# A change to a kernel

A Trainium2 kernel in raw Bass. Each change is traced through the code before it is run; then its result is given, and at the end why.

## The inputs

From the reference program:

~~~python
kernel_name = 'mk_gnn_preln_d4_gnn_r8_d1b5dc'
~~~

The reference program's inputs, by name, type and shape:

~~~text
x: float32 [384, 1024]
src: int32 [6144]
dst: int32 [6144]
edge_type_5: int32 [6144]
edge_type_8: int32 [6144]
edge_weight: float32 [6144]
L0_gnn_edge_type_weights: float32 [4]
L0_gnn_wq: float32 [1024, 1024]
L0_gnn_bq: float32 [1024]
L0_gnn_wk: float32 [1024, 1024]
L0_gnn_bk: float32 [1024]
L0_gnn_wv: float32 [1024, 1024]
L0_gnn_bv: float32 [1024]
L0_gnn_wiq: float32 [1024, 1024]
L0_gnn_biq: float32 [1024]
L0_gnn_wik: float32 [1024, 1024]
L0_gnn_bik: float32 [1024]
L0_gnn_wiv: float32 [1024, 1024]
L0_gnn_biv: float32 [1024]
L0_gnn_wo: float32 [1024, 1024]
L0_gnn_bo: float32 [1024]
L1_gnn_weight: float32 [8, 1024, 1024]
L1_gnn_root: float32 [1024, 1024]
L1_gnn_bias: float32 [1024]
L1_gnn_w_gate: float32 [2048, 1024]
L1_gnn_b_gate: float32 [1024]
L2_gnn_W_self0: float32 [1024, 1024]
L2_gnn_W_neigh0: float32 [1024, 1024]
L2_gnn_b0: float32 [1024]
L2_gnn_W_self1: float32 [1024, 1024]
L2_gnn_W_neigh1: float32 [1024, 1024]
L2_gnn_b1: float32 [1024]
L3_gnn_bias: float32 [1024]
~~~

## The kernel

This version passes the check below. Parts that the changes do not touch are left out, as marked.

~~~python
from contextlib import ExitStack
import concourse.bass as bass
from concourse import mybir
ALU = mybir.AluOpType
ACT = mybir.ActivationFunctionType
AX = mybir.AxisListType
F32 = mybir.dt.float32
F32R = mybir.dt.float32r
I32 = mybir.dt.int32
P = 128
RING = 4
EPS = 1e-5
MASKED = -1e30
def need(eng, sem, value):
    if not (isinstance(value, int) and value <= 0):
        eng.wait_ge(sem, value)
class Chain:
    def __init__(self, eng, sem):
        self.eng, self.sem, self.n = eng, sem, 0
    def __call__(self, instruction):
        self.n = self.n + 1
        instruction.then_inc(self.sem, 1)
        self.eng.wait_ge(self.sem, self.n)
def build(nc, x, src, dst, et5, et8, ew, etw, wq, bq, wk, bk, wv, bv, wiq, biq, wik, bik, wiv, biv,
          wo, bo, rel_w, root, bias1, w_gate, b_gate, w_self0, w_neigh0, b0, w_self1, w_neigh1, b1,
          bias3, out):
    N, D = x.shape
    E = src.shape[0]
    R = rel_w.shape[0]
    H = 16
    DH = D // H
    NT = N // P
    KT = D // P
    EC = E // P
    HALF = D // 2
# ... lines 36 to 41 stand in the diff
    with ctx:
        def sb(name, shape, dt, scope=ctx):
            return scope.enter_context(nc.sbuf_tensor(name, shape, dt))
        def sem(name):
            return ctx.enter_context(nc.semaphore(name))
        xres = sb("xres", [P, NT, D], F32)
        ident = sb("ident", [P, P], F32)
        ones_r = sb("ones_r", [P, P], F32R)
        total_r = sb("total_r", [P, NT, N], F32R)
# ... lines 51 to 62 stand in the diff
        met = sb("met", [P, 2, EC], F32)
        moved = sb("moved", [P, 3, EC], F32)
        picked = sb("picked", [P, 3, CHUNKS], F32)
        edge_val = sb("edge_val", [P, EC], F32)
        type_val = sb("type_val", [P, EC], F32)
        weight_sum = sb("weight_sum", [P, EC], F32)
        cell = sb("cell", [P, 3, EC], I32)
        brow = sb("brow", [P, D], F32)
        bcol = sb("bcol", [P, 7 * KT], F32)
        b_in = sb("b_in", [7 * KT, P], F32)
# ... lines 73 to 75 left out
        rstd = sb("rstd", [P, NT, 1], F32)
        shift = sb("shift", [P, NT, 1], F32)
# ... lines 78 to 86 left out
        with ExitStack() as scope:
            sb("left_over", [P, (3 * 2 * KT * N - NT * D)], F32, scope)
            h0 = sb("h0", [P, NT, D], F32, scope)
            e_in = sb("e_in", [EC, 4, P], I32, scope)
            e_row = sb("e_row", [EC, 4, P], F32, scope)
        with ExitStack() as scope:
            acts = sb("acts", [P, 4, 2, KT, N], F32R, scope)
# ... lines 94 to 119 left out
        rows_d = nc.dram_tensor("rows_d", (2, E), F32, kind="Internal").ap()
        mask_d = nc.dram_tensor("mask_d", (N * N + P, 1), F32, kind="Internal").ap()
        count_d = nc.dram_tensor("count_d", (R * N * N + P, 1), F32, kind="Internal").ap()
        weight_d = nc.dram_tensor("weight_d", (N * N + P, 1), F32, kind="Internal").ap()
        def plane(table, r):
            return table[r * N * N:(r + 1) * N * N, 0].rearrange("(t p n) -> p t n", p=P, n=N)
        ps = ctx.enter_context(nc.psum_tensor("ps", [P, 8, 512], F32))
# ... lines 127 to 134 stand in the diff
            v_turned v_hi v_lo
            q_cleared scores_ready scores_read exp_ready sum_inverted
# ... lines 137 to 140 left out
            mid_ready x_based x_done w3_hi w3_lo out_based out_psum out_done
            vec_chain pool_chain sum_ready inv_made held_vec held_pool""".split()
# ... lines 143 to 150 stand in the diff
        T_REL = T_ROOT + KT
        T_GX = T_REL + R * KT
# ... lines 153 to 157 left out
        T_END = T_N1 + KT
        W_CREDIT = RING
# ... lines 160 to 168 stand in the diff
        def use_of_slot(g, j):
            return (g * (KT // RING) + (j // RING + 1)) * 16 + (PIECES - 1) * 16 * (T_WO // RING)
        def use_in_pieces(g, j):
            return (g * (KT // RING) + (j // RING + 1)) * 16 * PIECES
        def hold(eng):
            eng.sem_inc(S["held_vec"] if eng is nc.vector else S["held_pool"], 1)
        def exists(i, o):
            return not isinstance(i, int) or i * 4 + o < H
        def is_head(i, o, n):
            return isinstance(i, int) and i * 4 + o == n
# ... lines 179 to 201 stand in the diff
                    sp_.wait_ge(S["total_made"], NT + (r - 1) * NT)
                sp_.dma_start(rel_r[:, r % 2, :, :].bitcast(F32), plane(count_d, r)).then_inc(rel_in[r % 2], 16)
            def load(t0, rows_of, n):
# ... lines 205 to 216 left out
                else:
                    with sp_.Fori(0, n) as i:
# ... lines 219 to 221 left out
            def load_in_pieces(g, of_tile, before):
                for j in range(KT):
                    before(g * KT + j)
                    need(sp_, S["tile_turned"], g * KT + j - RING + 1)
                    for b in range(PIECES):
                        sp_.dma_start(raw[j % RING][32 * b:32 * b + 32, :].rearrange("o (c f) -> o c f", c=4),
# ... lines 228 to 249 stand in the diff
                load_in_pieces(g + 3, w.rearrange("(j c o) (b f) -> j b o c f", j=KT, c=4, b=PIECES), tables)
            load(T_WO, rows(wo), 1)
            sp_.wait_ge(S["mask_scattered"], 16 * EC)
            sp_.dma_start(mask[:, :, :], plane(mask_d, 0)).then_inc(S["mask_in"], 16)
            def stage_q(i, o):
                r0 = DH * (o % 2)
                need(sp_, S["scores_ready"], (i * 4 + (o - 1)) * NT)
                sp_.dma_start(q_st[r0:r0 + DH, :, o % 2, :].bitcast(F32),
                              acts[r0:r0 + DH, 0, :, i * 2 + o // 2, :].bitcast(F32))\
# ... lines 259 to 279 left out
            sp_.wait_ge(S["counts_added"], 16 * EC)
# ... lines 281 to 298 left out
            sp_.wait_ge(S["weights_added"], 16 * EC)
            sp_.dma_start(sparse_w[:, :, :], plane(weight_d, 0)).then_inc(S["weight_in"], 16)
# ... lines 301 to 312 left out
        def _(pe):
            pe.wait_ge(S["ident_made"], 2)
            pe.wait_ge(S["edge_rows"], 1)
            for f in range(4):
# ... lines 317 to 323 stand in the diff
                    mm = pe.transpose(ps[:, 6 + y % 2, P * nt:P * nt + P],
                                      source[:, nt, P * f:P * f + P], ident[:, :])
                mm.then_inc(S["turned"], 1)
            def turn_weight(g, j):
# ... lines 328 to 330 left out
                for k in range(KT):
                    mm = pe.transpose(ps[:, 4 - 2 * (j % 2) + k // 4, P * (k % 4):P * (k % 4) + P],
                                      raw[j % RING][:, P * k:P * k + P], ident[:, :])
                mm.then_inc(S["weight_turned"], 1)
            def column_tile(g, j, a):
                pe.wait_ge(S["w_lo"], g * KT + (j + 1))
                i = 0
                for k in range(KT):
                    for stationary, moving in ((whi, 0), (whi, 1), (wlo, 0)):
                        mm = pe.matmul(ps[:, j % 2, 0:N], stationary[j % RING][:, k, :],
# ... lines 341 to 351 stand in the diff
                        turn_weight(g + 1, j + 2 - KT)
                    pe.wait_ge(S["out_lo"], g * KT + (j - 1 + O_CREDIT))
                    column_tile(g, j, a)
            with pe.Fori(0, 3) as g:
                eight_tiles(g, 0)
            with pe.Fori(3, 5) as g:
                eight_tiles(g, g - 2)
            eight_tiles(5, 3, True)
            def turn_v(m):
                for s in range(2):
                    need(pe, (S["v_hi"], S["v_lo"])[s], m)
                    for f in range(KT):
                        mm = pe.transpose(ps[:, 4 + 2 * s + f // 4, P * (f % 4):P * (f % 4) + P],
                                          acts[:, 2, s, f, P * m:P * m + P].bitcast(F32), ident[:, :])
                    mm.then_inc(S["v_turned"], 1)
            def scores(i, o):
                pe.wait_ge(q_staged[o % 2], i * 32 + 16 * (o // 2 + 1))
                for nt in range(NT):
                    need(pe, S["scores_read"], (i * 4 + (o - 1)) * NT + (nt + 1))
                    for n, (a, c) in enumerate(((0, 0), (0, 1), (1, 0))):
                        mm = pe.matmul(ps[:, nt, 0:N], q_st[:, a, o % 2, P * nt:P * nt + P],
                                       acts[:, 1, c, i * 2 + o // 2, :], start=n == 0, stop=n == 2)
                    mm.then_inc(S["scores_ready"], 1)
            def turn_probs(i, o):
                pe.wait_ge(S["probs_by_pool"], (i * 4 + (o + 1)) * (NT - 1))
                pe.wait_ge(S["probs_by_vec"], i * 4 + (o + 1))
                for m in range(NT):
                    need(pe, S["pt_lo"], (i * 4 + (o - 1)) * NT + (m + 1))
                    for nt in range(NT):
                        mm = pe.transpose(ps[:, NT + m, P * nt:P * nt + P],
                                          sc[:, o % 2, nt, P * m:P * m + P], ident[:, :])
                    mm.then_inc(S["probs_turned"], 1)
            def weigh_values(i, o):
# ... lines 385 to 389 left out
                for m in range(NT):
                    for a, c in ((0, 0), (0, 1), (1, 0)):
                        mm = pe.matmul(ps[:, 6 + o % 2, 0:N], v_st[:, o // 2 % 2, a, m, :],
# ... lines 393 to 418 left out
            def turn_y(j):
                pe.wait_ge(S["y_evacuated"], j + 1)
                need(pe, S["y_added"], j - 1)
                for nt in range(NT):
                    mm = pe.transpose(ps[:, 6 + j % 2, P * nt:P * nt + P],
# ... lines 424 to 433 left out
            def row_tile(t, slot, stationary, k, nt, first=False, last=False):
                for a, weight in ((0, whi_row), (0, wlo_row), (1, whi_row)):
                    for f in range(2):
                        mm = pe.matmul(ps[:, 2 * nt + f, :], stationary[a][:, k, P * nt:P * nt + P],
# ... lines 438 to 466 left out
            def sum_edges(q, edges, k):
# ... lines 468 to 470 left out
                for s in range(NT):
                    for a in range(2):
                        mm = pe.matmul(ps[:, 7 - k % 2, 0:N], h_row[a][:, s, P * k:P * k + P],
# ... lines 474 to 534 left out
            for k in range(KT):
                pe.wait_ge(S["turn_lo"], Y_U + k + 1)
# ... lines 537 to 546 left out
            pe.wait_ge(S["h_ready"], H_ALL[4])
            pe.wait_ge(S["agg_read"], (KT + 1) * (R + 2))
            for f in range(NT):
                turn(Y_H3 + f, h, f)
            pe.wait_ge(S["turn_lo"], Y_H3 + NT)
            pe.wait_ge(S["w3_lo"], 1)
            for nt in range(NT):
                i = 0
                for k in range(NT):
                    for a, w in ((0, 0), (0, 1), (1, 0)):
                        mm = pe.matmul(ps[:, nt, 0:N], h_t[a][:, k, P * nt:P * nt + P], w3[w][:, k, :],
                                       start=i == 0, stop=i == 3 * NT - 1)
                        i += 1
# ... lines 560 to 573 stand in the diff
            def norm_relu(n, nt, target, parts):
                act.wait_ge(S["shift_ready"], NT * n + nt + 1)
                for part in parts:
                    act.activation(target[:, nt, part], xres[:, nt, part], ACT.Relu, bias=shift[:, nt, :],
                                   scale=rstd[:, nt, :]).then_inc(S["h_ready"], 1)
            def turned_high(y, target):
                act.wait_ge(S["turned"], y + 1)
                act.activation(target, ps[:, 6 + y % 2, 0:N], ACT.Copy).then_inc(S["turn_hi"], 1)
            def layer_norm(n, target, parts, y0=None):
                norm_std(n, 0)
                norm_relu(n, 0, target, parts[:1])
                norm_std(n, 1)
                norm_std(n, 2)
                for nt in range(1, NT):
                    norm_relu(n, nt, target, parts[:1])
                if len(parts) > 1:
                    norm_relu(n, 0, target, parts[1:])
                    turned_high(y0, h_t[0][:, 0, :])
# ... lines 592 to 613 stand in the diff
                act.activation(whi[j % RING][:, :, :].rearrange("p f (c o) -> p f c o", c=4), wt_tiles[j % 2],
                               ACT.Copy).then_inc(S["w_hi"], 1)
            def column_high(g, j):
# ... lines 617 to 619 left out
                act.activation(whi[j % RING][:, :, :],
                               ps[:, b:b + 2, :].rearrange("p b (k n) -> p (b k) n", n=P), ACT.Copy)\
                   .then_inc(S["w_hi"], 1)
            def row_high(t, slot, use):
                act.wait_ge(raw_in[slot], use)
                act.wait_ge(S["w_used"], t + 1)
# ... lines 626 to 634 stand in the diff
                    if last and j >= KT - 2:
# ... lines 636 to 639 left out
                    act.activation(acts[:, a, 0, j, :], ps[:, j % 2, 0:N], ACT.Identity,
                                   bias=bcol[:, bass.ds(g * KT + j, 1)]).then_inc(S["out_hi"], 1)
            with act.Fori(0, 3) as g:
                eight_tiles(g, g + 1)
            with act.Fori(3, 5) as g:
                eight_tiles(g, g - 3)
            eight_tiles(5, 2, True)
            def exps(i, o):
                for nt in range(NT):
                    act.wait_ge(S["scores_read"], (i * 4 + o) * NT + (nt + 1))
                    act.activation(sc[:, o % 2, nt, :], sc[:, o % 2, nt, :], ACT.Exp, scale=-1.0,
                                   bias=nmax[:, o % 2, nt:nt + 1],
                                   accum_out=rsum[:, o % 2, nt:nt + 1]).then_inc(S["exp_ready"], 1)
            def head(i, o):
                for m in range(NT):
                    act.wait_ge(S["probs_turned"], (i * 4 + o) * NT + (m + 1))
                    act.wait_ge(S["pv_done"], i * 4 + (o - 1 + PV_CREDIT))
                    act.activation(pt[0][:, o % 2, m, :], ps[:, NT + m, 0:N], ACT.Copy).then_inc(S["pt_hi"], 1)
# ... lines 658 to 681 left out
            for j in range(KT):
# ... lines 683 to 688 left out
                act.activation(y_t[:, j % 2, :], ps[:, j % 2, 0:N], ACT.Identity,
                               bias=bcol[:, T_WO + j:T_WO + j + 1]).then_inc(S["y_evacuated"], 1)
# ... lines 691 to 736 left out
            for k in range(KT):
                row_high_at(T_GU + k + 2)
                if k < NT:
                    act.wait_ge(S["turned"], Y_U + KT)
# ... lines 741 to 745 left out
            for nt in range(NT):
                for f in range(2):
                    half = slice(HALF * f, HALF * f + HALF)
                    act.wait_ge(S["mid_ready"], 2 * nt + f + 1)
                    act.activation(h[:, nt, half], h[:, nt, half], ACT.Relu).then_inc(S["h_ready"], 1)
# ... lines 751 to 755 left out
            act.activation(w3[0][:, :, :], sparse_w[:, :, :], ACT.Copy).then_inc(S["w3_hi"], 1)
            relation(R + 1, T_N1, True)
            bias_row(bias3, "x_based", NT)
            layer_norm(3, h, [slice(0, N)])
            for f in range(NT):
                turned_high(Y_H3 + f, h_t[0][:, f, :])
        @block.vector
        def _(dve):
            link = Chain(dve, S["vec_chain"])
            dve.sem_inc(S["w_used"], W_CREDIT)
            dve.sem_inc(S["out_lo"], O_CREDIT)
            dve.sem_inc(S["head_lo"], O_CREDIT)
            dve.sem_inc(S["pv_done"], PV_CREDIT)
            dve.sem_inc(S["mean_lo"], 1)
# ... lines 770 to 783 stand in the diff
            dve.tensor_tensor(sp[:, 2, :], etw_b[:, :], sp[:, 1, :], ALU.max).then_inc(S["sp_max"], 1)
            def half_stats(nt, f):
                dve.bn_stats(stats[:, nt, f, :], xres[:, nt, HALF * f:HALF * f + HALF]).then_inc(S["half_stats_made"], 1)
# ... lines 787 to 793 left out
            def norm_shift(n, nt):
                dve.wait_ge(S["std_ready"], NT * n + nt + 1)
                link(dve.reciprocal(rstd[:, nt, :], std[:, nt, :]))
                dve.scalar_tensor_tensor(shift[:, nt, :], mv[:, nt, 0:1], -1.0, rstd[:, nt, :], ALU.mult, ALU.mult)\
                   .then_inc(S["shift_ready"], 1)
            def layer_norm(n, complete):
                complete(0, lambda: None)
                complete(1, lambda: norm_shift(n, 0))
# ... lines 802 to 844 stand in the diff
            def turn_tile(g, j):
                need(dve, S["w_lo"], g * KT + (j - 1))
                dve.wait_ge(raw_in[j % RING], use_in_pieces(g, j))
                dve.transpose(wt[j % 2], raw[j % RING][:, :]).then_inc(S["tile_turned"], 1)
            def tile_low(g, j):
                dve.wait_ge(S["w_hi"], g * KT + (j + 1))
                dve.tensor_tensor(wlo[j % RING][:, :, :].rearrange("p f (c o) -> p f c o", c=4), wt_tiles[j % 2],
                                  whi[j % RING][:, :, :].bitcast(F32).rearrange("p f (c o) -> p f c o", c=4),
                                  ALU.subtract).then_inc(S["w_lo"], 1)
            def column_low(g, j):
                dve.wait_ge(S["w_hi"], g * KT + (j + 1))
                b = 4 - 2 * (j % 2)
# ... lines 857 to 870 stand in the diff
                   .then_inc(S["w_lo"], 1)
            def eight_tiles(g, a, last=False):
                for j in range(KT):
                    if not last or j + 3 < KT:
                        turn_tile(g, j + 3)
                    if last and j >= KT - 2:
# ... lines 877 to 884 stand in the diff
                       .then_inc(S["out_lo"], 1)
# ... lines 886 to 888 left out
            def score_max(i, o):
                for nt in range(NT):
                    dve.wait_ge(S["scores_ready"], (i * 4 + o) * NT + (nt + 1))
                    need(dve, S["probs_turned"], (i * 4 + (o - 1)) * NT)
                    hold(dve)
                    dve.tensor_tensor_reduce(sc[:, o % 2, nt, :], ps[:, nt, 0:N], mask[:, nt, :], -SCALE, 3e38,
                                             ALU.add, ALU.min, nmax[:, o % 2, nt:nt + 1]).then_inc(S["scores_read"], 1)
# ... lines 896 to 898 left out
            def normalise(i, o):
                invert_sum(i, o, NT - 1)
                dve.wait_ge(S["sum_inverted"], (i * 4 + (o + 1)) * NT)
                dve.tensor_scalar(sc[:, o % 2, NT - 1, :], sc[:, o % 2, NT - 1, :], rinv[:, o % 2, NT - 1:NT],
                                  None, ALU.mult).then_inc(S["probs_by_vec"], 1)
            def head(i, o):
                for m in range(NT):
# ... lines 906 to 911 left out
                    dve.tensor_tensor(pt[1][:, o % 2, m, :], ps[:, NT + m, 0:N], pt[0][:, o % 2, m, :].bitcast(F32),
                                      ALU.subtract).then_inc(S["pt_lo"], 1)
# ... lines 914 to 927 left out
            for m in range(NT):
                dve.wait_ge(S["v_turned"], 2 * m + 2)
                dve.tensor_copy(v_rows[:, 1, m, :], ps[:, 6:8, :].rearrange("p b n -> p (b n)")).then_inc(S["v_lo"], 1)
# ... lines 931 to 935 left out
            with dve.Fori(0, 3) as i:
# ... lines 937 to 941 left out
            def add_y(j):
                dve.wait_ge(S["y_turned"], j + 1)
# ... lines 944 to 950 stand in the diff
                else:
# ... lines 952 to 959 left out
            def read_sums(q, k):
                dve.wait_ge(S["agg_ready"], q * (KT + 1) + (k + 2))
                need(dve, S["mean_lo"], q * KT + k)
                dve.tensor_tensor(mean_f[:, k % 2, :], ps[:, 7 - k % 2, 0:N], inv[:, :], ALU.mult)\
                   .then_inc(S["agg_read"], 1)
            def read_counts(q):
                dve.wait_ge(S["agg_ready"], q * (KT + 1) + 1)
                dve.tensor_scalar(cnt[:, :], ps[:, 6, 0:N], 1.0, None, ALU.max).then_inc(S["agg_read"], 1)
# ... lines 968 to 970 left out
            def own_product(n, t0, q):
                for k in range(KT):
                    row_low(t0 + k + 2, (k + 2) % RING)
                    if k + 2 < KT:
                        turned_low((Y_H1, Y_H2, Y_MID)[n] + k + 2, h_t[1][:, k + 2, :], h_t[0][:, k + 2, :])
                read_counts(q)
                read_sums(q, 0)
# ... lines 978 to 992 stand in the diff
                        row_low(t0 + (k + 2), (k + 2) % RING)
                    if k < KT - 1:
                        read_sums(q, k + 1)
                    if i is not None and k < CHUNKS:
# ... lines 997 to 1086 left out
            for nt in range(NT):
                dve.wait_ge(S["out_psum"], nt + 1)
                dve.wait_ge(S["out_based"], nt + 1)
                dve.tensor_tensor(u[:, nt, 0:N], u[:, nt, 0:N], ps[:, nt, 0:N], ALU.add).then_inc(S["out_done"], 1)
        @block.gpsimd
        def _(pool):
            link = Chain(pool, S["pool_chain"])
            pool.memset(ident[:, :], 0.0).then_inc(S["ident_made"], 1)
            pool.wait_ge(S["ident_made"], 1)
            pool.affine_select(out=ident[:, :], in_=ident[:, :], compare_op=ALU.not_equal, fill=1.0, base=0,
                               pattern=[[-1, P]], channel_multiplier=1).then_inc(S["ident_made"], 1)
            pool.memset(total_r[:, :, :].bitcast(F32), 0.0).then_inc(S["zeros_made"], 1)
            pool.memset(order[:, :], 1.0).then_inc(S["order_made"], 1)
            pool.wait_ge(S["order_made"], 1)
# ... lines 1101 to 1136 stand in the diff
            for o in range(2):
                for a in range(2):
# ... lines 1139 to 1160 stand in the diff
                    pool.tensor_tensor(h_row[1][:, nt, :], h[:, nt, :], h_row[0][:, nt, :].bitcast(F32), ALU.subtract)\
                        .then_inc(S["row_lo"], 1)
            def mean_low(q, k):
                pool.wait_ge(S["mean_hi"], q * KT + (k + 1))
                pool.tensor_tensor(mean[1][:, k % 2, :], mean_f[:, k % 2, :], mean[0][:, k % 2, :].bitcast(F32),
                                   ALU.subtract).then_inc(S["mean_lo"], 1)
            def count_in(r, nt):
# ... lines 1168 to 1170 left out
                    pool.wait_ge(S["total_made"], NT)
                pool.wait_ge(rel_in[r % 2], 16 * (r // 2 + 1))
# ... lines 1173 to 1178 stand in the diff
                                        weight_sum[:, c:c + 1], None, compute_op=ALU.add)\
                    .then_inc(S["weights_added"], 16)
            row_parts(0)
            for nt in range(NT):
                pool.sem_inc(S["total_made"], 1)
# ... lines 1184 to 1196 left out
            for nt in range(NT):
# ... lines 1198 to 1200 left out
                pool.tensor_tensor(xres[:, nt, :], xres[:, nt, :], h[:, nt, :], ALU.add).then_inc(S["gate_sum"], 1)
            pool.wait_ge(S["gate_sum"], NT)
            for nt in range(NT - 1):
                pool.wait_ge(S["gate_product"], 2 * nt + 2)
                pool.tensor_tensor(xres[:, nt, :], xres[:, nt, :], h[:, nt, :], ALU.add).then_inc(S["x_gated"], 1)
# ... lines 1206 to 1210 left out
            for nt in range(NT):
                pool.tensor_tensor(xres[:, nt, :], xres[:, nt, :], brow[:, :], ALU.add).then_inc(S["x_based"], 1)
# ... lines 1213 to 1240 left out
~~~

## The check

Each version is built for the chip and then run in the instruction-level simulator with its race detector on. The run must end, and the outputs must be finite and agree with the reference within bounds. A version can fail by a data race, a semaphore race, a deadlock, NaN or inf, wrong values, a read of memory that it has not written, or a refusal by the build. The simulator fills memory that was never written with NaN and refuses most reads of bytes that still belong to an earlier tile.

## Change 1, to the kernel above

~~~diff
--- before.py
+++ after.py
@@ -36,6 +36,7 @@
     SCALE = float(DH) ** -0.5
     CHUNKS = EC // R
     LATER = 8.0 * P
+    LAG = 30
     assert N == NT * P and D == KT * P and E == EC * P and DH == 64 and EC == R * CHUNKS
     PIECES = P // 32
     ctx = ExitStack()
@@ -51,12 +52,11 @@
         sparse_w = sb("sparse_w", [P, NT, N], F32)
         mask = sb("mask", [P, NT, N], F32)
         rel_r = sb("rel_r", [P, 2, NT, N], F32R)
-        rows_b = sb("rows_b", [P, 2, 2, CHUNKS * P], F32)
+        rows_b = sb("rows_b", [P, RING, CHUNKS * P], F32)
         e_col = sb("e_col", [P, 4, EC], F32)
         spare_i = sb("spare_i", [P, 2], I32)
         etw_b = sb("etw_b", [P, 4], F32)
         sp = sb("sp", [P, 6, 4], F32)
-        diag = sb("diag", [P, P], F32)
         spare = sb("spare", [P, 2], F32)
         order = sb("order", [P, P], F32)
         same = sb("same", [P, 2, P], F32)
@@ -127,8 +127,9 @@
         names = """x_in edges_in etw_in bcol_in brow_in out_stored
             rows_stored mask_based tables_zeroed weights_zeroed mask_in weight_in mask_scattered counts_added weights_added
             ident_made order_made spare_made zeros_made ones_made mask_base_made
-            key_made edge_rows edges_turned edge_cols edges_moved met_made rows_free picks_made cells_made
+            key_made edge_rows edges_turned edge_cols edges_moved met_made rows_free
             sp_max sp_exp sp_ln sp_made type_val_made weight_sums total_made
+            start_turned start_hi start_lo bcol_made
             half_stats_made var_ready std_ready shift_ready h_ready
             turned turn_hi turn_lo
             tile_turned weight_turned w_hi w_lo w_used out_hi out_lo
@@ -143,8 +144,9 @@
         S = {n: sem(n) for n in names}
         raw_in = [sem(f"raw_in{i}") for i in range(RING)]
         q_staged = [sem(f"q_staged_{s}") for s in ("even", "odd")]
-        rows_in = [sem(f"rows_in{i}") for i in range(2)]
+        rows_in = [sem(f"rows_in{i}") for i in range(RING)]
         rel_in = [sem(f"rel_in{i}") for i in range(2)]
+        x_part = [sem(f"x_part{nt}") for nt in range(NT)]
         v_staged = [sem(f"v_staged_{s}") for s in ("even", "odd")]
         T_WO = 6 * KT
         T_ROOT = 7 * KT
@@ -160,9 +162,10 @@
         O_CREDIT = 2
         PV_CREDIT = 3
         S_CREDIT = 2
-        Y_H0, Y_H1 = 0, KT
-        Y_U, Y_H2 = 2 * KT, 3 * KT
-        Y_MID, Y_H3 = 4 * KT, 5 * KT
+        Y_H1, Y_U, Y_H2, Y_MID, Y_H3 = (KT * n for n in range(5))
+        START = ((0, 0, KT), (1, 0, KT), (2, 0, KT // 2), (2, KT // 2, KT))
+        def start_block(nt, k0, k1):
+            return ps[:, 2 + 2 * nt + k0 // 4:2 + 2 * nt + k1 // 4, :].rearrange("p b (k n) -> p (b k) n", n=P)
         H_FIRST = (3, 7, 13, 21, 25)
         H_ALL = (4, 10, 16, 22, 25)
         KEY, REL_KEY, KEY_T, TYPE = range(4)
@@ -179,23 +182,23 @@
         block = ctx.enter_context(nc.Block())
         @block.sync
         def _(sp_):
-            for f, field in enumerate((src, dst, et8, et5)):
+            x_rows = x.rearrange("(t p) d -> p t d", p=P)
+            sp_.dma_start(xres[:, 0, :], x_rows[:, 0, :]).then_inc(x_part[0], 16)
+            for f, field in enumerate((src, dst)):
                 sp_.dma_start(e_in[:, f, :], field.rearrange("(c p) -> c p", p=P)).then_inc(S["edges_in"], 16)
-            sp_.dma_start(xres[:, :, :], x.rearrange("(t p) d -> p t d", p=P)).then_inc(S["x_in"], 16)
-            def key_rows(piece):
-                need(sp_, S["rows_free"], piece - 1)
-                for f in range(2):
-                    sp_.dma_start(rows_b[:, piece % 2, f, :],
-                                  rows_d[f, piece * CHUNKS * P:(piece + 1) * CHUNKS * P].partition_broadcast(P))\
-                       .then_inc(rows_in[piece % 2], 16)
-            def weight_rows(piece):
-                sp_.wait_ge(S["rows_free"], R + piece - 1)
-                sp_.dma_start(rows_b[:, piece % 2, 0, :],
-                              rows_d[0, piece * CHUNKS * P:(piece + 1) * CHUNKS * P].partition_broadcast(P))\
-                   .then_inc(rows_in[piece % 2], 16)
-                sp_.dma_start(rows_b[:, piece % 2, 1, :],
-                              ew[piece * CHUNKS * P:(piece + 1) * CHUNKS * P].partition_broadcast(P))\
-                   .then_inc(rows_in[piece % 2], 16)
+            for nt in range(1, NT):
+                sp_.dma_start(xres[:, nt, :], x_rows[:, nt, :]).then_inc(x_part[nt], 16)
+            def key_rows(s):
+                need(sp_, S["rows_free"], s - RING + 1)
+                sp_.dma_start(rows_b[:, s % RING, :],
+                              rows_d[s // R, s % R * CHUNKS * P:(s % R + 1) * CHUNKS * P].partition_broadcast(P))\
+                   .then_inc(rows_in[s % RING], 16)
+            def weight_rows(r):
+                for f, row in enumerate((rows_d[0], ew)):
+                    s = 2 * R + 2 * r + f
+                    sp_.wait_ge(S["rows_free"], s - RING + 1)
+                    sp_.dma_start(rows_b[:, s % RING, :], row[r * CHUNKS * P:(r + 1) * CHUNKS * P]
+                                  .partition_broadcast(P)).then_inc(rows_in[s % RING], 16)
             def relation_counts(r):
                 if r >= 2:
                     sp_.wait_ge(S["agg_ready"], (r - 1) * (KT + 1))
@@ -228,22 +231,26 @@
                                       of_tile[j, b]).then_inc(raw_in[j % RING], 16)
             zeros = total_r[:, :, :].bitcast(F32)
             def tables(t):
-                if t == RING:
+                if t == 1:
                     sp_.wait_ge(S["edge_rows"], 1)
                     sp_.dma_start(rows_d.rearrange("f (c p) -> c f p", p=P), e_row[:, KEY:REL_KEY + 1, :])\
                        .then_inc(S["rows_stored"], 16)
+                if t == 2:
                     sp_.wait_ge(S["rows_stored"], 16)
                     key_rows(0)
                     key_rows(1)
-                    sp_.wait_ge(S["mask_base_made"], 1)
+                    sp_.wait_ge(S["mask_base_made"], 1 + NT)
                     sp_.dma_start(plane(mask_d, 0), mask[:, :, :]).then_inc(S["mask_based"], 16)
+                if t == 4:
+                    key_rows(2)
+                    key_rows(3)
                     sp_.wait_ge(S["zeros_made"], 1)
-                if RING <= t < RING + R:
-                    sp_.dma_start(plane(count_d, t - RING), zeros).then_inc(S["tables_zeroed"], 16)
-                if t == RING + R:
+                if t % 3 == 2 and RING <= t // 3 + 1 < 2 * R:
+                    key_rows(t // 3 + 1)
+                if t % 3 == 0 and 2 <= t // 3 < R + 2:
+                    sp_.dma_start(plane(count_d, t // 3 - 2), zeros).then_inc(S["tables_zeroed"], 16)
+                if t == 3 * (R + 2):
                     sp_.dma_start(plane(weight_d, 0), zeros).then_inc(S["weights_zeroed"], 16)
-                if t % CHUNKS == 4 and 2 <= t // CHUNKS + 1 < R:
-                    key_rows(t // CHUNKS + 1)
             for g, w in enumerate((wq, wk, wv)):
                 load_in_pieces(g, w.rearrange("(c j o) (b f) -> j b o c f", c=4, j=KT, b=PIECES), tables)
             for g, w in enumerate((wiq, wik, wiv)):
@@ -317,7 +324,7 @@
                 mm = pe.transpose(ps[:, 0, EC * f:EC * f + EC], e_row[:, f, :], ident[0:EC, 0:EC])
             mm.then_inc(S["edges_turned"], 1)
             pe.wait_ge(S["bcol_in"], 16 * 7)
-            pe.transpose(ps[:, 5, 0:7 * KT], b_in[:, :], ident[0:7 * KT, 0:7 * KT]).then_inc(S["edges_turned"], 1)
+            pe.transpose(ps[:, 1, 0:7 * KT], b_in[:, :], ident[0:7 * KT, 0:7 * KT]).then_inc(S["edges_turned"], 1)
             def turn(y, source, f):
                 need(pe, S["turn_lo"], y - 1)
                 for nt in range(NT):
@@ -341,11 +348,15 @@
                                        acts[:, a, moving, k, :], start=i == 0, stop=i == 3 * KT - 1)
                         i += 1
                 mm.then_inc(S["w_used"], 1)
-            pe.wait_ge(S["h_ready"], H_ALL[0])
-            for r in range(KT):
-                turn(Y_H0 + r, h0, r)
-            pe.wait_ge(S["edge_cols"], 2)
-            pe.wait_ge(S["turn_lo"], Y_H0 + KT)
+            for n, (nt, k0, k1) in enumerate(START):
+                pe.wait_ge(S["h_ready"], n + 1)
+                for k in range(k0, k1):
+                    mm = pe.transpose(ps[:, 2 + 2 * nt + k // 4, P * (k % 4):P * (k % 4) + P],
+                                      h0[:, nt, P * k:P * k + P], ident[:, :])
+                mm.then_inc(S["start_turned"], 1)
+            pe.wait_ge(S["edge_cols"], 1)
+            pe.wait_ge(S["bcol_made"], 1)
+            pe.wait_ge(S["start_lo"], len(START))
             def eight_tiles(g, a, last=False):
                 for j in range(KT):
                     if last and j >= KT - 2:
@@ -560,14 +571,16 @@
                 mm.then_inc(S["out_psum"], 1)
         @block.scalar
         def _(act):
-            act.wait_ge(S["ones_made"], 2)
-            act.activation(ones_r[:, :], same[:, 0, :], ACT.Copy).then_inc(S["ones_made"], 1)
             act.dma_start(etw_b[:, :], etw.partition_broadcast(P)).then_inc(S["etw_in"], 16)
+            for f, field in ((2, et8), (3, et5)):
+                act.dma_start(e_in[:, f, :], field.rearrange("(c p) -> c p", p=P)).then_inc(S["edges_in"], 16)
             for g, b in enumerate((bq, bk, bv, biq, bik, biv, bo)):
                 act.dma_start(b_in[KT * g:KT * g + KT, :].rearrange("j (c o) -> j c o", c=4) if g < 3
                               else b_in[KT * g:KT * g + KT, :],
                               b.rearrange("(c j o) -> j c o", c=4, j=KT) if g < 3
                               else b.rearrange("(j p) -> j p", p=P)).then_inc(S["bcol_in"], 16)
+            act.wait_ge(S["ones_made"], 2)
+            act.activation(ones_r[:, :], same[:, 0, :], ACT.Copy).then_inc(S["ones_made"], 1)
             def norm_std(n, nt):
                 act.wait_ge(S["var_ready"], NT * n + nt + 1)
                 act.activation(std[:, nt, :], mv[:, nt, 1:2], ACT.Sqrt, bias=epsc[:, 0:1]).then_inc(S["std_ready"], 1)
@@ -592,22 +605,31 @@
                     norm_relu(n, 1, target, parts[1:])
                     turned_high(y0 + 1, h_t[0][:, 1, :])
                     norm_relu(n, 2, target, parts[1:])
-            def norm_relu_0(nt, blocks):
+            def norm_relu_0(nt, k0, k1):
                 act.wait_ge(S["shift_ready"], nt + 1)
-                for part in blocks:
-                    act.activation(h0[:, nt, :].rearrange("p (f b i) -> p b f i", f=KT, b=4)[:, part],
-                                   xres[:, nt, :].rearrange("p (b f i) -> p b f i", f=KT, b=4)[:, part],
-                                   ACT.Relu, bias=shift[:, nt, :], scale=rstd[:, nt, :]).then_inc(S["h_ready"], 1)
+                act.activation(h0[:, nt, :].rearrange("p (f b i) -> p b f i", f=KT, b=4)[:, :, k0:k1],
+                               xres[:, nt, :].rearrange("p (b f i) -> p b f i", f=KT, b=4)[:, :, k0:k1],
+                               ACT.Relu, bias=shift[:, nt, :], scale=rstd[:, nt, :]).then_inc(S["h_ready"], 1)
+            def start_high(n):
+                nt, k0, k1 = START[n]
+                act.wait_ge(S["start_turned"], n + 1)
+                act.activation(acts[:, 0, 0, k0:k1, P * nt:P * nt + P], start_block(nt, k0, k1), ACT.Copy)\
+                   .then_inc(S["start_hi"], 1)
             HALVES = [slice(0, HALF), slice(HALF, D)]
             act.wait_ge(S["sp_max"], 1)
             act.activation(sp[:, 3, :], sp[:, 2, :], ACT.Exp, scale=-1.0).then_inc(S["sp_exp"], 1)
             act.wait_ge(S["sp_exp"], 1)
             act.activation(sp[:, 4, :], sp[:, 3, :], ACT.Ln, bias=1.0).then_inc(S["sp_ln"], 1)
-            for nt in range(NT):
-                norm_std(0, nt)
-            norm_relu_0(0, [slice(0, 4)])
-            norm_relu_0(1, [slice(0, 4)])
-            norm_relu_0(2, [slice(0, 2), slice(2, 4)])
+            norm_std(0, 0)
+            norm_std(0, 1)
+            norm_relu_0(*START[0])
+            norm_std(0, 2)
+            norm_relu_0(*START[1])
+            start_high(0)
+            norm_relu_0(*START[2])
+            norm_relu_0(*START[3])
+            act.wait_ge(S["edges_turned"], 2)
+            act.activation(bcol[:, :], ps[:, 1, 0:7 * KT], ACT.Copy).then_inc(S["bcol_made"], 1)
             def tile_high(g, j):
                 act.wait_ge(S["tile_turned"], g * KT + (j + 1))
                 act.wait_ge(S["w_used"], g * KT + (j + 1))
@@ -626,9 +648,10 @@
                 act.activation(whi_row[slot], raw[slot][:, :], ACT.Copy).then_inc(S["w_hi"], 1)
             def row_high_at(t):
                 row_high(t, t % RING, use_of_slot(t // KT, t % KT))
-            for r in range(KT):
-                turned_high(Y_H0 + r, acts[:, 0, 0, r, :])
+            start_high(1)
             tile_high(0, 0)
+            start_high(2)
+            start_high(3)
             tile_high(0, 1)
             def eight_tiles(g, a, last=False):
                 for j in range(KT):
@@ -770,14 +793,6 @@
             dve.sem_inc(S["weight_sums"], S_CREDIT)
             dve.memset(epsc[:, :], EPS).then_inc(S["ones_made"], 1)
             dve.memset(same[:, 0, :], 1.0).then_inc(S["ones_made"], 1)
-            dve.wait_ge(S["edges_in"], 16 * 4)
-            dve.scalar_tensor_tensor(e_row[:, KEY, :], e_in[:, 0, :], float(N), e_in[:, 1, :], ALU.mult, ALU.add)\
-               .then_inc(S["key_made"], 1)
-            dve.scalar_tensor_tensor(e_row[:, KEY_T, :], e_in[:, 1, :], float(N), e_in[:, 0, :], ALU.mult, ALU.add)
-            dve.tensor_copy(e_row[:, TYPE, :], e_in[:, 3, :])
-            dve.wait_ge(S["key_made"], 1)
-            dve.scalar_tensor_tensor(e_row[:, REL_KEY, :], e_in[:, 2, :], float(N * N), e_row[:, KEY, :],
-                                     ALU.mult, ALU.add).then_inc(S["edge_rows"], 1)
             dve.wait_ge(S["etw_in"], 16)
             link(dve.tensor_scalar(sp[:, 0, :], etw_b[:, :], 0.0, None, ALU.max))
             link(dve.tensor_scalar(sp[:, 1, :], etw_b[:, :], -1.0, None, ALU.mult))
@@ -802,43 +817,47 @@
                 complete(2, lambda: None)
                 norm_shift(n, 1)
                 norm_shift(n, 2)
-            dve.wait_ge(S["edges_turned"], 2)
-            dve.tensor_copy(e_col[:, :, :], ps[:, 0, 0:4 * EC].rearrange("p (f c) -> p f c", f=4))\
-               .then_inc(S["edge_cols"], 1)
-            dve.tensor_copy(bcol[:, :], ps[:, 5, 0:7 * KT]).then_inc(S["edge_cols"], 1)
-            dve.wait_ge(S["spare_made"], 1)
-            dve.tensor_copy(spare[:, :], spare_i[:, :]).then_inc(S["spare_made"], 1)
-            dve.wait_ge(S["x_in"], 16)
-            for nt in range(NT):
+            def start_stats(nt):
+                dve.wait_ge(x_part[nt], 16)
                 norm_stats(0, nt)
+            start_stats(0)
+            dve.wait_ge(S["edges_in"], 16 * 4)
+            dve.scalar_tensor_tensor(e_row[:, KEY, :], e_in[:, 0, :], float(N), e_in[:, 1, :], ALU.mult, ALU.add)\
+               .then_inc(S["key_made"], 1)
+            dve.scalar_tensor_tensor(e_row[:, KEY_T, :], e_in[:, 1, :], float(N), e_in[:, 0, :], ALU.mult, ALU.add)
+            dve.tensor_copy(e_row[:, TYPE, :], e_in[:, 3, :])
+            dve.wait_ge(S["key_made"], 1)
+            dve.scalar_tensor_tensor(e_row[:, REL_KEY, :], e_in[:, 2, :], float(N * N), e_row[:, KEY, :],
+                                     ALU.mult, ALU.add).then_inc(S["edge_rows"], 1)
+            start_stats(1)
+            norm_shift(0, 0)
             dve.wait_ge(S["sp_ln"], 1)
             link(dve.tensor_tensor(sp[:, 5, :], sp[:, 0, :], sp[:, 4, :], ALU.add))
             dve.tensor_scalar(sp[:, 5, :], sp[:, 5, :], 1.0 / SCALE, None, ALU.mult).then_inc(S["sp_made"], 1)
+            start_stats(2)
+            norm_shift(0, 1)
+            dve.wait_ge(S["edges_turned"], 1)
+            dve.tensor_copy(e_col[:, :, :], ps[:, 0, 0:4 * EC].rearrange("p (f c) -> p f c", f=4))\
+               .then_inc(S["edge_cols"], 1)
+            norm_shift(0, 2)
+            dve.wait_ge(S["ident_made"], 2)
+            dve.wait_ge(S["mask_base_made"], 1)
+            dve.wait_ge(S["sp_made"], 1)
             for nt in range(NT):
-                norm_shift(0, nt)
-            dve.wait_ge(S["spare_made"], 2)
-            dve.wait_ge(S["edge_cols"], 1)
-            for i, (f, of) in enumerate(((KEY, 0), (REL_KEY, 1), (KEY_T, 0))):
-                dve.tensor_scalar(moved[:, i, :], e_col[:, f, :], spare[:, of:of + 1], None, ALU.subtract)\
-                   .then_inc(S["edges_moved"], 1)
-            dve.wait_ge(S["order_made"], 2)
-            dve.wait_ge(S["ones_made"], 3)
-            def meet(c):
-                j = c % CHUNKS
+                block_of = mask[:, nt, P * nt:P * nt + P]
+                dve.scalar_tensor_tensor(block_of, ident[:, :], sp[:, 5, 3:4], block_of, ALU.mult, ALU.add)                   .then_inc(S["mask_base_made"], 1)
+            def meet(n):
+                s, j = divmod(n, CHUNKS)
+                f, c = divmod(n, EC)
                 if j == 0:
-                    dve.wait_ge(rows_in[c // CHUNKS % 2], 32 * (c // CHUNKS // 2 + 1))
-                for f in range(2):
-                    need(dve, S["met_made"], 2 * c + f - 1)
-                    ins = dve.scalar_tensor_tensor(same[:, f, :],
-                                                   rows_b[:, c // CHUNKS % 2, f, P * j:P * j + P],
-                                                   e_col[:, KEY + f, c:c + 1], order[:, :], ALU.is_equal, ALU.mult,
-                                                   accum_out=met[:, f, c:c + 1])
-                    ins.then_inc(S["met_made"], 1)
+                    dve.wait_ge(rows_in[s % RING], 16 * (s // RING + 1))
+                need(dve, S["met_made"], n - 1)
+                dve.scalar_tensor_tensor(same[:, n % 2, :], rows_b[:, s % RING, P * j:P * j + P],
+                                         e_col[:, KEY + f, c:c + 1], order[:, :], ALU.is_equal, ALU.mult,
+                                         accum_out=met[:, f, c:c + 1]).then_inc(S["met_made"], 1)
                 if j == CHUNKS - 1:
-                    dve.wait_ge(S["met_made"], 2 * c + 2)
+                    dve.wait_ge(S["met_made"], n + 1)
                     dve.sem_inc(S["rows_free"], 1)
-            for c in range(CHUNKS):
-                meet(c)
             def turned_low(y, target, hi):
                 dve.wait_ge(S["turn_hi"], y + 1)
                 dve.tensor_tensor(target, ps[:, 6 + y % 2, 0:N], hi.bitcast(F32), ALU.subtract).then_inc(S["turn_lo"], 1)
@@ -857,14 +876,25 @@
                 dve.tensor_tensor(wlo[j % RING][:, :, :],
                                   ps[:, b:b + 2, :].rearrange("p b (k n) -> p (b k) n", n=P),
                                   whi[j % RING][:, :, :].bitcast(F32), ALU.subtract).then_inc(S["w_lo"], 1)
-            dve.wait_ge(S["h_ready"], H_ALL[0])
+            def start_low(n):
+                nt, k0, k1 = START[n]
+                dve.wait_ge(S["start_hi"], n + 1)
+                dve.tensor_tensor(acts[:, 0, 1, k0:k1, P * nt:P * nt + P], start_block(nt, k0, k1),
+                                  acts[:, 0, 0, k0:k1, P * nt:P * nt + P].bitcast(F32), ALU.subtract)\
+                   .then_inc(S["start_lo"], 1)
+            dve.wait_ge(S["h_ready"], 1)
             turn_tile(0, 0)
+            start_low(0)
+            start_low(1)
+            tile_low(0, 0)
+            start_low(2)
+            start_low(3)
+            dve.wait_ge(S["h_ready"], len(START))
             turn_tile(0, 1)
-            for r in range(KT):
-                turned_low(Y_H0 + r, acts[:, 0, 1, r, :], acts[:, 0, 0, r, :])
-            tile_low(0, 0)
             turn_tile(0, 2)
             tile_low(0, 1)
+            dve.wait_ge(S["order_made"], 2)
+            dve.wait_ge(S["ones_made"], 3)
             def row_low(t, slot):
                 dve.wait_ge(S["w_hi"], t + 1)
                 dve.tensor_tensor(wlo_row[slot], raw[slot][:, :], whi_row[slot].bitcast(F32), ALU.subtract)\
@@ -877,8 +907,8 @@
                         column_low(g + 1, j + 2 - KT)
                     else:
                         tile_low(g, j + 2)
-                    if CHUNKS + g * KT + j < EC:
-                        meet(CHUNKS + g * KT + j)
+                    for n in range(2):
+                        meet(2 * (g * KT + j) + n)
                     dve.wait_ge(S["out_hi"], g * KT + (j + 1))
                     dve.scalar_tensor_tensor(acts[:, a, 1, j, :], ps[:, j % 2, 0:N], bcol[:, bass.ds(g * KT + j, 1)],
                                              acts[:, a, 0, j, :].bitcast(F32), ALU.add, ALU.subtract)\
@@ -944,7 +974,7 @@
                 dve.tensor_tensor(xres[:, :, P * j:P * j + P], xres[:, :, P * j:P * j + P],
                                   ps[:, 6 + j % 2, 0:N].rearrange("p (t n) -> p t n", t=NT), ALU.add)\
                    .then_inc(S["y_added"], 1)
-            dve.wait_ge(S["x_in"], 32)
+            dve.wait_ge(S["x_in"], 16)
             for j in range(KT):
                 if j + 2 < KT:
                     column_low(6, j + 2)
@@ -978,15 +1008,16 @@
             def sum_weights(r, i, j):
                 c = r * CHUNKS + j
                 if j == 0:
-                    dve.wait_ge(rows_in[i], 32 * (R // 2) + (r * 16 - 16 * i + 32))
+                    for f in range(2):
+                        dve.wait_ge(rows_in[2 * i + f], 16 * (2 * R // RING) + (r * 8 - 8 * i + 16))
                 dve.wait_ge(S["weight_sums"], c + 1)
                 col = bass.ds(c, 1)
-                dve.scalar_tensor_tensor(same[:, j % 2, :], rows_b[:, i, 0, P * j:P * j + P], e_col[:, KEY, col],
-                                         rows_b[:, i, 1, P * j:P * j + P], ALU.is_equal, ALU.mult,
+                dve.scalar_tensor_tensor(same[:, j % 2, :], rows_b[:, 2 * i, P * j:P * j + P], e_col[:, KEY, col],
+                                         rows_b[:, 2 * i + 1, P * j:P * j + P], ALU.is_equal, ALU.mult,
                                          accum_out=weight_sum[:, col]).then_inc(S["weight_sums"], 1)
                 if j == CHUNKS - 1:
                     dve.wait_ge(S["weight_sums"], c + 1 + S_CREDIT)
-                    dve.sem_inc(S["rows_free"], 1)
+                    dve.sem_inc(S["rows_free"], 2)
             def relation(q, t0, last, i=None):
                 for k in range(KT):
                     if not isinstance(t0, int) or t0 + k + 2 < T_END:
@@ -1101,36 +1132,37 @@
             pool.affine_select(out=order[:, :], in_=order[:, :], compare_op=ALU.is_ge, fill=LATER, base=0,
                                pattern=[[-1, P]], channel_multiplier=1).then_inc(S["order_made"], 1)
             link(pool.iota(spare_i[:, 0:1], pattern=[[0, 1]], base=N * N, channel_multiplier=1))
-            pool.iota(spare_i[:, 1:2], pattern=[[0, 1]], base=R * N * N, channel_multiplier=1)\
-                .then_inc(S["spare_made"], 1)
+            link(pool.iota(spare_i[:, 1:2], pattern=[[0, 1]], base=R * N * N, channel_multiplier=1))
+            link(pool.tensor_copy(spare[:, :], spare_i[:, :]))
             link(pool.memset(mask[:, :, :], MASKED / SCALE))
-            link(pool.affine_select(out=mask[:, :, :], in_=mask[:, :, :], compare_op=ALU.not_equal, fill=0.0, base=0,
-                                    pattern=[[-P, NT], [1, N]], channel_multiplier=-1))
+            pool.affine_select(out=mask[:, :, :], in_=mask[:, :, :], compare_op=ALU.not_equal, fill=0.0, base=0,
+                               pattern=[[-P, NT], [1, N]], channel_multiplier=-1).then_inc(S["mask_base_made"], 1)
             pool.wait_ge(S["sp_made"], 1)
-            link(pool.tensor_scalar(diag[:, :], ident[:, :], sp[:, 5, 3:4], None, ALU.mult))
-            for nt in range(NT):
-                block_of = mask[:, nt, P * nt:P * nt + P]
-                ins = pool.tensor_tensor(block_of, block_of, diag[:, :], ALU.add)
-                if nt < NT - 1:
-                    link(ins)
-            ins.then_inc(S["mask_base_made"], 1)
             pool.wait_ge(S["edge_cols"], 1)
+            for i, (f, of) in enumerate(((KEY, 0), (REL_KEY, 1), (KEY_T, 0))):
+                link(pool.tensor_scalar(moved[:, i, :], e_col[:, f, :], spare[:, of:of + 1], None, ALU.subtract))
             link(pool.tensor_scalar(type_val[:, :], e_col[:, TYPE, :], 0.0, sp[:, 5, 3:4], ALU.is_equal, ALU.mult))
             for t in range(1, 5):
                 link(pool.tensor_scalar(edge_val[:, :], e_col[:, TYPE, :], float(t), sp[:, 5, t - 1:t],
                                         ALU.is_equal, ALU.mult))
                 link(pool.tensor_tensor(type_val[:, :], type_val[:, :], edge_val[:, :], ALU.add))
-            def cells(piece):
+            def cells(i, f, piece):
                 cs = slice(piece * CHUNKS, (piece + 1) * CHUNKS)
-                pool.wait_ge(S["met_made"], 2 * (piece + 1) * CHUNKS)
-                for i, f in enumerate((0, 1, 0)):
-                    link(pool.tensor_scalar(picked[:, i, :], met[:, f, cs], LATER, None, ALU.is_lt))
-                    link(pool.tensor_tensor(picked[:, i, :], picked[:, i, :], moved[:, i, cs], ALU.mult))
-                    link(pool.tensor_scalar(cell[:, i, cs], picked[:, i, :], spare[:, i % 2:i % 2 + 1], None, ALU.add))
-            def scatter(c):
+                pool.wait_ge(S["met_made"], f * EC + (piece + 1) * CHUNKS)
+                link(pool.tensor_scalar(picked[:, i, :], met[:, f, cs], LATER, None, ALU.is_lt))
+                link(pool.tensor_tensor(picked[:, i, :], picked[:, i, :], moved[:, i, cs], ALU.mult))
+                link(pool.tensor_scalar(cell[:, i, cs], picked[:, i, :], spare[:, i % 2:i % 2 + 1], None, ALU.add))
+            def scatter_mask(c):
                 need(pool, S["mask_scattered"], 16 * c)
                 pool.indirect_dma_start(mask_d, bass.IndirectOffsetOnAxis(ap=cell[:, 0, c:c + 1], axis=0),
                                         type_val[:, c:c + 1], None).then_inc(S["mask_scattered"], 16)
+                if c % CHUNKS == CHUNKS - 2 and c + 2 < EC:
+                    cells(0, 0, c // CHUNKS + 1)
+            def add_counts(c):
+                if c == 0:
+                    pool.wait_ge(S["tables_zeroed"], 16 * R)
+                if c % CHUNKS == 0:
+                    cells(1, 1, c // CHUNKS)
                 need(pool, S["counts_added"], 16 * c)
                 pool.indirect_dma_start(count_d, bass.IndirectOffsetOnAxis(ap=cell[:, 1, c:c + 1], axis=0),
                                         met[:, 1, c:c + 1], None, compute_op=ALU.add).then_inc(S["counts_added"], 16)
@@ -1139,22 +1171,24 @@
                     r0 = DH * (1 - o)
                     pool.memset(q_st[r0:r0 + DH, a, o, :].bitcast(F32), 0.0).then_inc(S["q_cleared"], 1)
                     pool.wait_ge(S["q_cleared"], 2 * o + a + 1)
-            pool.wait_ge(S["edges_moved"], 3)
+            cells(0, 0, 0)
             pool.wait_ge(S["mask_based"], 16)
-            pool.wait_ge(S["tables_zeroed"], 16 * R)
-            for piece in range(R):
-                cells(piece)
-                for c in range(piece * CHUNKS, (piece + 1) * CHUNKS):
-                    scatter(c)
+            for c in range(EC):
+                scatter_mask(c)
+                if c >= LAG:
+                    add_counts(c - LAG)
             def normalise(i, o):
                 for nt in range(NT - 1):
                     pool.wait_ge(S["sum_inverted"], (i * 4 + o) * NT + (nt + 1))
                     hold(pool)
                     pool.tensor_scalar(sc[:, o % 2, nt, :], sc[:, o % 2, nt, :], rinv[:, o % 2, nt:nt + 1],
                                        None, ALU.mult).then_inc(S["probs_by_pool"], 1)
-            with pool.Fori(0, H // 4) as i:
+            for i in range(H // 4):
                 for o in range(4):
                     normalise(i, o)
+                    add_counts(EC - LAG + i * 4 + o)
+            for c in range(EC - LAG + H, EC):
+                add_counts(c)
             def row_parts(n):
                 for nt in range(NT):
                     pool.wait_ge(S["row_hi"], NT * n + nt + 1)
@@ -1173,6 +1207,8 @@
                 pool.tensor_tensor(total_r[:, nt, :], total_r[:, nt, :].bitcast(F32),
                                    rel_r[:, r % 2, nt, :].bitcast(F32), ALU.add).then_inc(S["total_made"], 1)
             def add_weights(c):
+                if c % CHUNKS == 0:
+                    cells(2, 0, c // CHUNKS)
                 pool.wait_ge(S["weight_sums"], c + 1 + S_CREDIT)
                 need(pool, S["weights_added"], 16 * c)
                 pool.indirect_dma_start(weight_d, bass.IndirectOffsetOnAxis(ap=cell[:, 2, c:c + 1], axis=0),
~~~

### Trace

1. Hunks in order.
 - `LAG = 30`.
 - `rows_b` goes from [2, 2, CHUNKS*P] to [RING, CHUNKS*P], the same bytes; `diag` goes.
 - Semaphores: `picks_made`, `cells_made` out; `start_*`, `bcol_made`, four `rows_in`, `x_part` in.
 - `Y_*` shift down by KT; `START` and `start_block` use banks 2-7.
 - SP: x per row tile, single-row key pieces, a new `tables` schedule.
 - PE: bias transpose to bank 1, twelve-bank-slice start transposes.
 - ACT: DMAs first, `norm_relu_0`, `start_high`, bcol copy.
 - DVE: reordered start, mask diagonal, `meet(n)`, `start_low`, `sum_weights`.
 - Pool: spare, moved, `cells(i, f, piece)`, split scatters, unrolled heads, `cells` in `add_weights`.

2. Sizes. H = 16 and DH = 64 give D = 1024, KT = 8; START names three row tiles, so NT = 3, N = 384. `eight_tiles` now meets twice per tile over 48 tiles, n = 0..95. `f, c = divmod(n, EC)` stays in `met[:, 2, EC]` if EC = 48. The schedule `t % 3 == 2` with `t // 3 + 1 < 2 * R` ends at t = 44, s = 15, so R = 8, CHUNKS = 6, and 6 × 8 = 48 agrees. The old guard `CHUNKS + g * KT + j < EC` needs integer g on DVE, so `divmod` works on integers.

3. Start-up waits: can they form a cycle? DVE makes `sp_max` from `etw_in`, which ACT's first DMA feeds. `start_stats(0)` needs x_part[0], SP's first DMA. `edges_in` 64 is two DMAs from SP and two from ACT, all waited for. ACT does std 0 and std 1; DVE does stats 1 before shift 0, so std 1 is available. `norm_relu_0(*START[0])` needs shift 0. Std 2 needs stats 2, which DVE runs after `sp_ln`; ACT issued that earlier. Shift 2 follows `edges_turned` 1, from PE after `edge_rows` and `bcol_in`. No cycle: each wait points to earlier work.

4. PSUM at the start. `edges_turned` 1 covers the four transposes in bank 0; DVE reads bank 0 while PE may write bank 1. `bcol` is read by ACT from bank 1 after `edges_turned` 2; the Trainium skill's tensor-engine page states that matmuls complete in program order, so 2 does mean the second.
 START: nt = 0 uses banks 2-3, nt = 1 banks 4-5, (2, 0, 4) bank 6, (2, 4, 8) bank 7. `start_block(2, 4, 8)` is 7:8. DVE's `start_low(n)` follows `start_hi` n+1 on the same banks, and ACT is then on others. PE reuses banks 0-5 only after `edge_cols` 1, `bcol_made` 1 and `start_lo` 4. No two engines meet in a bank.

5. Does `h0` hold what the transposes read? The slice `[:, :, k0:k1]` cuts f in (p, b, f, i), so START[2] writes columns 0-511 of row tile 2 and the transposes take k = 0..3. `h_ready` gets four increments, matching H_ALL[0] = 4. `bcol` readers: ACT's output copy follows PE's column tile, which waited for `bcol_made`; DVE follows `out_hi`.

6. Weight tiles around it. `turn_tile(0, 0)` now runs at `h_ready` 1 where formerly 4. Does `wt[0]` share bytes with xres or h0? Its definition is among the lines left out. The later `h_ready` 4 wait before `turn_tile(0, 1)` and the second x load would fit `wt[0]` over row tile 0, whose ReLU read is exactly what `h_ready` 1 marks; this remains unproved.
 Order: DVE turn 0, low(0), low(1), tile_low 0 (needs w_hi 1), low(2), low(3), turn 1, turn 2 (w_lo 1), tile_low 1. ACT: start_high(1), tile_high 0, start_high(2), (3), tile_high 1. Every wait is fed. Turn 2 needs SP past t = 2, where it waits `mask_base_made` 4; DVE issued those increments earlier.

7. Mask diagonal. Pool's affine_select gives 1; DVE waits for that 1, `ident_made` 2 and its own `sp_made`. Could DVE's increments meet its own wait for 1? They come after it. SP waits for all 4, so nothing is ambiguous. The three blocks are disjoint, and all operands are SBUF fp32.

8. `e_col` read by `meet` without the old `edge_cols` wait: stale? `norm_shift(0, 2)` after the copy contains `link(...)`, which waits for a later DVE instruction to complete, and the skill's PSUM page calls the VectorE queue strict FIFO. The turn 2 chain passes through `mask_base_made` as well. `same[:, 0, :]` is guarded by `ones_made` 3, `order` by `order_made` 2, both now just before the tiles. Closed.

9. Key pieces. s = n // 6; slot s % 4; wait `16 * (s // RING + 1)`.
 - s = 0, 1 are sent at t = 2, s = 2, 3 at t = 4.
 - s = 4 at t = 11 needs rows_free 1; piece 0 ends at DVE tile 2, which has asked for raw tiles only to 5.
 - s = 9 at t = 26 needs 6; piece 5 ends at tile 17.
 - s = 15 at t = 44 needs 12; piece 11 ends at tile 35, and tile 45 starts piece 15.
 `rows_free` rises only after `met_made` n + 1. `need(met_made, n - 1)` clears the double-buffered `same`. Final rows_free is 16.

10. Weight pieces. r = 0: s = 16, 17 wait 13, 14; r = 2: 17, 18, and `sem_inc(rows_free, 2)` after r = 0 gives 18. `sum_weights`: r = 0 waits 64 + 16 = 80, the fifth use of slots 0 and 1; r = 1, i = 1 also 80 in slots 2, 3; r = 2 waits 96. One DMA per slot is in flight, so the counts are unambiguous.

11. Tables. Counts are zeroed at t = 6, 9, .., 27: eight DMAs; weights at t = 30. `zeros_made` is awaited at t = 4. `add_counts(0)` waits 16 * 8. e_row is read out by t = 2 under `rows_stored`, before group 2 could fill `acts[:, 3]` above it.

12. Pool. `cells(0, 0, 0)` waits met_made 6; at c = 4, 10, .., 40 the next piece is made, before c = 6, .., 42. `add_counts(0)` comes after `scatter_mask(30)`; c = 0, 6, 12 need met_made 54, 60, 66. DVE tiles do not wait for Pool there. Heads add 18..33, the tail 34..47: 48 in all, so `counts_added` reaches 768. SP's wait for 768 follows the head staging setup in the printed order; the staging loops themselves are left out. `moved`, `spare`, `cell` writes are linked; met columns read by the DMA are covered by `cells`. `add_weights` uses `c:c + 1` slices, which suggests integer c; its call is left out.

13. `Y_*`: `turn_hi` and `turn_lo` lose the eight start tiles and every base falls by 8, parity kept. The first turn at y = 0 needs no `turn_lo`, and formerly its wait was already met. `x_in` falls to 16, since the first load moved to `x_part`.

14. Forecast: no fault follows from the printed lines. The riskiest new access is the early `turn_tile(0, 0)` into `wt[0]`, whose address is unprinted; among printed ones it is reusing banks 2-7, closed by `pe.wait_ge(S["start_lo"], len(START))`. A pass is expected; the residual is a race over `wt[0]` or a left-out call.

Verdict before the run: it passes the check (chance of passing: 80 in 100).

### Result

The version passed the check.

## Why change 1 passed

A near version was refused by the build:

~~~text
ValueError: I-8232: Engine Pool is invalid for TensorScalarPtr instruction. Must be DVE. A scalar_tensor_tensor runs only on the Vector engine (DVE), and the compiler refuses the program. Use nc.vector.scalar_tensor_tensor
  line 1274, in kernel: build(nc, *args)
  line 1116, in build: @block.gpsimd
  line 1137, in _: ins = pool.scalar_tensor_tensor(block_of, ident[:, :], sp[:, 5, 3:4], block_of, ALU.mult, ALU.add)
~~~

From that version to this one:

~~~diff
--- before.py
+++ after.py
@@ -240,5 +240,5 @@
                     key_rows(0)
                     key_rows(1)
-                    sp_.wait_ge(S["mask_base_made"], 1)
+                    sp_.wait_ge(S["mask_base_made"], 1 + NT)
                     sp_.dma_start(plane(mask_d, 0), mask[:, :, :]).then_inc(S["mask_based"], 16)
                 if t == 4:
@@ -841,4 +841,10 @@
                .then_inc(S["edge_cols"], 1)
             norm_shift(0, 2)
+            dve.wait_ge(S["ident_made"], 2)
+            dve.wait_ge(S["mask_base_made"], 1)
+            dve.wait_ge(S["sp_made"], 1)
+            for nt in range(NT):
+                block_of = mask[:, nt, P * nt:P * nt + P]
+                dve.scalar_tensor_tensor(block_of, ident[:, :], sp[:, 5, 3:4], block_of, ALU.mult, ALU.add)                   .then_inc(S["mask_base_made"], 1)
             def meet(n):
                 s, j = divmod(n, CHUNKS)
@@ -969,5 +975,5 @@
                                   ps[:, 6 + j % 2, 0:N].rearrange("p (t n) -> p t n", t=NT), ALU.add)\
                    .then_inc(S["y_added"], 1)
-            dve.wait_ge(S["x_in"], 32)
+            dve.wait_ge(S["x_in"], 16)
             for j in range(KT):
                 if j + 2 < KT:
@@ -1130,13 +1136,7 @@
             link(pool.tensor_copy(spare[:, :], spare_i[:, :]))
             link(pool.memset(mask[:, :, :], MASKED / SCALE))
-            link(pool.affine_select(out=mask[:, :, :], in_=mask[:, :, :], compare_op=ALU.not_equal, fill=0.0, base=0,
-                                    pattern=[[-P, NT], [1, N]], channel_multiplier=-1))
+            pool.affine_select(out=mask[:, :, :], in_=mask[:, :, :], compare_op=ALU.not_equal, fill=0.0, base=0,
+                               pattern=[[-P, NT], [1, N]], channel_multiplier=-1).then_inc(S["mask_base_made"], 1)
             pool.wait_ge(S["sp_made"], 1)
-            for nt in range(NT):
-                block_of = mask[:, nt, P * nt:P * nt + P]
-                ins = pool.scalar_tensor_tensor(block_of, ident[:, :], sp[:, 5, 3:4], block_of, ALU.mult, ALU.add)
-                if nt < NT - 1:
-                    link(ins)
-            ins.then_inc(S["mask_base_made"], 1)
             pool.wait_ge(S["edge_cols"], 1)
             for i, (f, of) in enumerate(((KEY, 0), (REL_KEY, 1), (KEY_T, 0))):
~~~

The place where this change could most easily break is the mask diagonal. The Pool's `diag` multiply and three adds are gone, and one fused operation per row tile replaces them. That operation is legal on one engine only: the near version issued `pool.scalar_tensor_tensor(block_of, ident[:, :], sp[:, 5, 3:4], block_of, ALU.mult, ALU.add)`, and the build answered "Engine Pool is invalid for TensorScalarPtr instruction. Must be DVE". The rule comes from the message. The passing version issues the same operands as `dve.scalar_tensor_tensor`.

Moving it splits the mask between two engines, so three lines carry the order. Pool's `affine_select` now does `.then_inc(S["mask_base_made"], 1)`; DVE waits for that 1, besides `ident_made` 2 and `sp_made` 1, before it rewrites the diagonal blocks in place; SP waits `1 + NT` before it stores `mask`. With NT = 3 that is one Pool increment and three DVE increments, 4 in all.

The near version also kept `dve.wait_ge(S["x_in"], 32)`, although the first x load now increments `x_part`. Its build stopped earlier, so the effect of that wait is not run; the passing version waits for 16.

On a chip. No chip run of this version is shown, and a pass in the simulator leaves that open.

The trace in hindsight. The forecast was right. Step 7 closes the order of the mask diagonal: increment 1 from Pool, three from DVE, SP waiting for all 4. It says "all operands are SBUF fp32" but leaves out that only DVE accepts the instruction, the point on which the near version fell. Step 13 closes the `x_in` count. Recounted, the 48 tiles, 16 pieces, weight waits of 80, 80 and 96, and 48 count scatters agree with the code.

Two details are false, and neither changes the forecast. Step 3 puts `edges_turned` 1 after `bcol_in`, but PE increments it before `pe.wait_ge(S["bcol_in"], 16 * 7)`, so only `edges_turned` 2 needs the bias rows. The "twelve" of step 1 matches no count in the code: `START` gives 8 + 8 + 4 + 4 = 24 transposes into the six banks 2-7. Step 6 rested on left-out lines for the address of `wt[0]`, steps 10 and 12 partly for the calls of `weight_rows` and `add_weights` and the staging loops. The result settles, for the simulator, the doubts over `wt[0]` and those calls.

To carry over. When an arithmetic step moves to another engine or is fused, check that the instruction exists on that engine, then recount every semaphore the old block incremented: here `scalar_tensor_tensor` is for DVE only, and `mask_base_made` had to rise to `1 + NT`.
